# finish_layer0: deeper software pipeline across the sync, tensor, scalar and vector engines

A Trainium2 kernel in raw Bass, reviewed for correctness before it was run.

## The reference

~~~python
import numpy as np
import jax
import jax.numpy as jnp
def _softmax(x, axis=-1):
    return jax.nn.softmax(x, axis=axis)
def _gelu(x):
    return jax.nn.gelu(x, approximate=True)
def _silu(x):
    return jax.nn.silu(x)
def _sigmoid(x):
    return jax.nn.sigmoid(x)
def _layernorm(x, axis=-1, eps=1e-5):
    m = jnp.mean(x, axis=axis, keepdims=True)
    v = jnp.var(x, axis=axis, keepdims=True)
    return (x - m) / jnp.sqrt(v + eps)
def _scatter_add(tgt, idx, src, axis=0):
    return tgt.at[idx].add(src)
def _segment_sum(src, seg, n):
    return jax.ops.segment_sum(src, seg, n)
kernel_name = 'mk_conv_preact_d2_conv_nhwc64_2f6f09'
def setup_inputs(seed: int = 0):
    np.random.seed(seed)
    _w = jnp.asarray
    def _rec_inputs():
        import jax
        import jax.numpy as jnp
        _gk = jax.random.key(seed)
        x = -0.0003929 + 0.9999 * jax.random.normal(jax.random.fold_in(_gk, 1), (1, 512, 512, 64), jnp.float32)
        return x
    x = _rec_inputs()
    def _L0_conv_setup():
        import jax, jax.numpy as jnp
        import numpy as np
        B, L, D, H = (1, 512, 64, 64)
        EPS = 1e-05
        def _ln(x, w, b):
            mu = jnp.mean(x, axis=-1, keepdims=True)
            var = jnp.var(x, axis=-1, keepdims=True)
            return (x - mu) * jax.lax.rsqrt(var + EPS) * w + b
        key = jax.random.key(seed)
        ks = jax.random.split(key, 16)
        s = 0.02
        return {'x': jax.random.normal(ks[0], (B, L, L, D), dtype=jnp.float32), 'sequence_mask': jax.random.randint(ks[1], (B, L), 0, 2, dtype=jnp.int32), 'norm_w': jnp.ones((D,), jnp.float32), 'norm_b': jnp.zeros((D,), jnp.float32), 'left_w': jax.random.normal(ks[2], (D, H), jnp.float32) * s, 'left_b': jnp.zeros((H,), jnp.float32), 'right_w': jax.random.normal(ks[3], (D, H), jnp.float32) * s, 'right_b': jnp.zeros((H,), jnp.float32), 'lgate_w': jax.random.normal(ks[4], (D, H), jnp.float32) * s, 'lgate_b': jnp.ones((H,), jnp.float32), 'rgate_w': jax.random.normal(ks[5], (D, H), jnp.float32) * s, 'rgate_b': jnp.ones((H,), jnp.float32), 'ogate_w': jax.random.normal(ks[6], (D, D), jnp.float32) * s, 'ogate_b': jnp.ones((D,), jnp.float32), 'onorm_w': jnp.ones((H,), jnp.float32), 'onorm_b': jnp.zeros((H,), jnp.float32), 'out_w': jax.random.normal(ks[7], (H, D), jnp.float32) * s, 'out_b': jnp.zeros((D,), jnp.float32)}
    _L0_conv_all = _L0_conv_setup()
    _L0_conv_in = {k: v for k, v in _L0_conv_all.items() if k in ('sequence_mask', 'norm_w', 'norm_b', 'left_w', 'left_b', 'right_w', 'right_b', 'lgate_w', 'lgate_b', 'rgate_w', 'rgate_b', 'ogate_w', 'ogate_b', 'onorm_w', 'onorm_b', 'out_w', 'out_b', )}
    del _L0_conv_all
    def _L1_conv_setup():
        import jax, jax.numpy as jnp
        import numpy as np
        MODES = 12
        IN_C = 64
        OUT_C = 64
        key = jax.random.key(seed)
        k1, k2, k3 = jax.random.split(key, 3)
        x = jax.random.normal(k1, (8, 256, 256, IN_C), dtype=jnp.float32)
        w_real = jax.random.normal(k2, (IN_C, OUT_C, MODES, MODES), dtype=jnp.float32) * 0.01
        w_imag = jax.random.normal(k3, (IN_C, OUT_C, MODES, MODES), dtype=jnp.float32) * 0.01
        return {'x': x, 'w_real': w_real, 'w_imag': w_imag}
    _L1_conv_all = _L1_conv_setup()
    _L1_conv_in = {k: v for k, v in _L1_conv_all.items() if k in ('w_real', 'w_imag', )}
    del _L1_conv_all
    return {
        "x": x,
        "L0_conv_sequence_mask": _L0_conv_in["sequence_mask"],
        "L0_conv_norm_w": _L0_conv_in["norm_w"],
        "L0_conv_norm_b": _L0_conv_in["norm_b"],
        "L0_conv_left_w": _L0_conv_in["left_w"],
        "L0_conv_left_b": _L0_conv_in["left_b"],
        "L0_conv_right_w": _L0_conv_in["right_w"],
        "L0_conv_right_b": _L0_conv_in["right_b"],
        "L0_conv_lgate_w": _L0_conv_in["lgate_w"],
        "L0_conv_lgate_b": _L0_conv_in["lgate_b"],
        "L0_conv_rgate_w": _L0_conv_in["rgate_w"],
        "L0_conv_rgate_b": _L0_conv_in["rgate_b"],
        "L0_conv_ogate_w": _L0_conv_in["ogate_w"],
        "L0_conv_ogate_b": _L0_conv_in["ogate_b"],
        "L0_conv_onorm_w": _L0_conv_in["onorm_w"],
        "L0_conv_onorm_b": _L0_conv_in["onorm_b"],
        "L0_conv_out_w": _L0_conv_in["out_w"],
        "L0_conv_out_b": _L0_conv_in["out_b"],
        "L1_conv_w_real": _L1_conv_in["w_real"],
        "L1_conv_w_imag": _L1_conv_in["w_imag"],
    }
def reference(x, L0_conv_sequence_mask, L0_conv_norm_w, L0_conv_norm_b, L0_conv_left_w, L0_conv_left_b, L0_conv_right_w, L0_conv_right_b, L0_conv_lgate_w, L0_conv_lgate_b, L0_conv_rgate_w, L0_conv_rgate_b, L0_conv_ogate_w, L0_conv_ogate_b, L0_conv_onorm_w, L0_conv_onorm_b, L0_conv_out_w, L0_conv_out_b, L1_conv_w_real, L1_conv_w_imag):
    import jax
    import jax.numpy as jnp
    def _L0_conv_ref(x, sequence_mask, norm_w, norm_b, left_w, left_b, right_w, right_b, lgate_w, lgate_b, rgate_w, rgate_b, ogate_w, ogate_b, onorm_w, onorm_b, out_w, out_b):
        import jax, jax.numpy as jnp
        import numpy as np
        B, L, D, H = (1, 512, 64, 64)
        EPS = 1e-05
        def _ln(x, w, b):
            mu = jnp.mean(x, axis=-1, keepdims=True)
            var = jnp.var(x, axis=-1, keepdims=True)
            return (x - mu) * jax.lax.rsqrt(var + EPS) * w + b
        xn = _ln(x, norm_w, norm_b)
        left = xn @ left_w + left_b
        right = xn @ right_w + right_b
        m = sequence_mask.astype(xn.dtype)
        mask = (m[:, :, None] * m[:, None, :])[..., None]
        left = left * mask
        right = right * mask
        left = left * jax.nn.sigmoid(xn @ lgate_w + lgate_b)
        right = right * jax.nn.sigmoid(xn @ rgate_w + rgate_b)
        out_gate = jax.nn.sigmoid(xn @ ogate_w + ogate_b)
        out = jnp.einsum('bkjd,bkid->bijd', left, right)
        out = _ln(out, onorm_w, onorm_b)
        out = out @ out_w + out_b
        return out * out_gate
    def _L1_conv_ref(x, w_real, w_imag):
        import jax, jax.numpy as jnp
        import numpy as np
        MODES = 12
        IN_C = 64
        OUT_C = 64
        xc = jnp.transpose(x, (0, 3, 1, 2)).astype(jnp.complex64)
        x_ft = jnp.fft.fft2(xc, axes=(-2, -1))
        x_ft = x_ft[:, :, :MODES, :MODES]
        w = w_real + 1j * w_imag
        out_ft = jnp.einsum('bcmn,comn->bomn', x_ft, w)
        B = x.shape[0]
        H, W = (x.shape[1], x.shape[2])
        out_full = jnp.zeros((B, OUT_C, H, W), dtype=jnp.complex64)
        out_full = out_full.at[:, :, :MODES, :MODES].set(out_ft)
        out = jnp.fft.ifft2(out_full, axes=(-2, -1))
        return jnp.transpose(jnp.real(out), (0, 2, 3, 1))
    def _gn(v, G=32, eps=1e-5):
        B_, H_, W_, C_ = v.shape
        g = v.reshape(B_, H_, W_, G, C_ // G)
        m = jnp.mean(g, axis=(1, 2, 4), keepdims=True)
        s = jnp.var(g, axis=(1, 2, 4), keepdims=True)
        return ((g - m) / jnp.sqrt(s + eps)).reshape(v.shape)
    def _ln_c(v, eps=1e-6):
        m = jnp.mean(v, axis=-1, keepdims=True)
        s = jnp.var(v, axis=-1, keepdims=True)
        return (v - m) / jnp.sqrt(s + eps)
    def _ln_t(v, eps=1e-5):
        m = jnp.mean(v, axis=-1, keepdims=True)
        s = jnp.var(v, axis=-1, keepdims=True)
        return (v - m) / jnp.sqrt(s + eps)
    def _to_tokens(v):
        B_, H_, W_, C_ = v.shape
        return v.reshape(B_, H_ * W_, C_)
    def _from_tokens(t, like):
        return t.reshape(like.shape)
    x = x + _L0_conv_ref(_gn(x), L0_conv_sequence_mask, L0_conv_norm_w, L0_conv_norm_b, L0_conv_left_w, L0_conv_left_b, L0_conv_right_w, L0_conv_right_b, L0_conv_lgate_w, L0_conv_lgate_b, L0_conv_rgate_w, L0_conv_rgate_b, L0_conv_ogate_w, L0_conv_ogate_b, L0_conv_onorm_w, L0_conv_onorm_b, L0_conv_out_w, L0_conv_out_b)
    x = x + _L1_conv_ref(_gn(x), L1_conv_w_real, L1_conv_w_imag)
    return x
_drawn_inputs = setup_inputs
def setup_inputs(seed=0):
    import zlib
    import numpy as np
    out = dict(_drawn_inputs(seed))
    spreads = {'L0_conv_norm_w': (1.0, 0.6),
     'L0_conv_norm_b': (0.0, 0.603),
     'L0_conv_left_b': (0.0, 0.537),
     'L0_conv_right_b': (0.0, 0.731),
     'L0_conv_lgate_b': (1.0, 0.6),
     'L0_conv_rgate_b': (1.0, 0.6),
     'L0_conv_ogate_b': (1.0, 0.6),
     'L0_conv_onorm_w': (1.0, 0.6),
     'L0_conv_onorm_b': (0.0, 0.686),
     'L0_conv_out_b': (0.0, 0.1)}
    factors = {'L0_conv_left_w': 4.187,
     'L0_conv_right_w': 3.934,
     'L0_conv_lgate_w': 23.353,
     'L0_conv_rgate_w': 31.853,
     'L0_conv_ogate_w': 8.0,
     'L1_conv_w_real': 8.0,
     'L1_conv_w_imag': 42.002}
    for name, (base, spread) in spreads.items():
        noise = np.random.default_rng([zlib.crc32(name.encode()), seed]).standard_normal(out[name].shape)
        drawn = base * np.exp(spread * noise) if base else spread * noise
        out[name] = jnp.asarray(drawn.astype(out[name].dtype))
    for name, factor in factors.items():
        out[name] = (out[name] * factor).astype(out[name].dtype)
    return out
~~~

## The kernel before

This version passed the check below.

Parts that the change does not touch are left out, as marked.

~~~python
from contextlib import ExitStack
import numpy as np
import concourse.bass as bass
from concourse import mybir
F32 = mybir.dt.float32
BF16 = mybir.dt.bfloat16
I32 = mybir.dt.int32
ALU = mybir.AluOpType
ACT = mybir.ActivationFunctionType
AX = mybir.AxisListType
P = 128
L = 512
C = 64
G = 32
CG = C // G
MODES = 12
M2 = 2 * MODES
TOK = L * L
TR = 8
NT = L // TR
UN = TR // 2
WT = L // P
H = L // 2
EPS = 1e-5
DMA = 16
STATS_T = 256
NCHUNK = TOK // (P * STATS_T)
# ... lines 28 to 51 left out
class Tools:
    def __init__(self, nc, ctx, phase):
        self.nc, self.ctx, self.phase = nc, ctx, phase
    def sb(self, name, shape, dt=F32):
        return self.ctx.enter_context(self.nc.sbuf_tensor(f"{self.phase}_{name}", shape, dt))
    def ps(self, name, shape):
        n = int(np.prod(shape[1:]))
        banks = -(-n // 512)
        whole = self.ctx.enter_context(self.nc.psum_tensor(f"{self.phase}_{name}_ps", [shape[0], banks * 512], F32))
# ... lines 61 to 65 left out
    def sem(self, name):
        return self.ctx.enter_context(self.nc.semaphore(f"{self.phase}_{name}"))
def chained(eng, sem, start=0):
    n = [start]
    def link(instruction):
        n[0] += 1
        instruction.then_inc(sem, 1)
        eng.wait_ge(sem, n[0])
    return link
def statistics_of_x(nc, x, keep):
    with ExitStack() as ctx:
        t = Tools(nc, ctx, "st")
        xc = [t.sb(f"x{b}", [P, STATS_T, C]) for b in range(2)]
# ... lines 79 to 96 left out
        def _(sp):
            for b in range(2):
                sp.dma_start(xc[b][:, :, :], x_v[b]).then_inc(loaded[b], DMA)
            with sp.Fori(1, NCHUNK // 2) as j:
                for b in range(2):
                    sp.wait_ge(chunk_done, 2 * j + b - 1)
                    sp.dma_start(xc[b][:, :, :], x_v[2 * j + b]).then_inc(loaded[b], DMA)
        @block.vector
        def _(dve):
            with dve.Fori(0, NCHUNK // 2) as j:
                for b in range(2):
                    dve.wait_ge(loaded[b], DMA * j + DMA)
# ... lines 109 to 134 left out
def prepare(nc, ins, tab, keep):
    with ExitStack() as ctx:
        t = Tools(nc, ctx, "pr")
        names = ["left", "lgate", "right", "rgate", "ogate"]
# ... lines 139 to 178 left out
        root_ready = t.sem("root_ready")
        loads = []
        for i, n in enumerate(names):
            for h in range(2):
                loads.append((w_raw[h * C:(h + 1) * C, i, :], ins[f"L0_conv_{n}_w"]))
        for h in range(2):
            rows = slice(h * C, (h + 1) * C)
            def col(v):
                return v.rearrange("(c o) -> c o", o=1)
            loads.append((nw[rows, :], col(ins["L0_conv_norm_w"])))
            loads.append((nb[rows, :], col(ins["L0_conv_norm_b"])))
            loads.append((onw[rows, :], col(ins["L0_conv_onorm_w"])))
            loads.append((ow[rows, :], ins["L0_conv_out_w"]))
            for i, n in enumerate(names[:4]):
                loads.append((bias_in[rows, i:i + 1], col(ins[f"L0_conv_{n}_b"])))
        loads.append((onb[:, :], ins["L0_conv_onorm_b"].rearrange("(c o) -> c o", o=1)))
        loads.append((row_in[:, 0, :], ins["L0_conv_ogate_b"].rearrange("(o c) -> o c", o=1)))
        loads.append((row_in[:, 1, :], ins["L0_conv_out_b"].rearrange("(o c) -> o c", o=1)))
        loads.append((mask_col[:, :], ins["L0_conv_sequence_mask"].rearrange("a (p t) -> (a p) t", t=WT)))
        loads.append((mask_row[:, :], ins["L0_conv_sequence_mask"]))
        loads.append((centre[:, :], tab["t_centre"]))
        loads.append((select[:, :, :], tab["t_select"]))
        loads.append((keep.ident[:, :], tab["t_ident"]))
        loads.append((keep.basis[:, :, :], tab["t_basis"]))
        loads.append((keep.inverse[:, :], tab["t_inverse"]))
        loads.append((keep.average[:, :], tab["t_average"]))
        loads.append((keep.pair[:, :], tab["t_pair"]))
        block = ctx.enter_context(nc.Block())
        @block.sync
        def _(sp):
            for dst, src in loads:
                sp.dma_start(dst, src).then_inc(loaded, DMA)
        @block.gpsimd
# ... lines 212 to 224 left out
        def _(pe):
            pe.wait_ge(loaded, DMA * len(loads))
            pe.wait_ge(scaled_ready, 1)
            pe.matmul(w_ps[:, :, :], centre[:, :], w_scaled[:, :, :], start=True, stop=True)
# ... lines 229 to 233 left out
            pe.wait_ge(pool_set, 7)
            pe.matmul(c_ps[:, :], onb_wide[:, :], ow[0:C, :], start=True, stop=False)
            pe.matmul(c_ps[:, :], ones_row[:, :], row_in[:, 1, :], start=False, stop=True)
            pe.wait_ge(row_ready, 1)
            pe.matmul(m_ps[:, :], ones_row[:, :], maskf_row[:, :], start=True, stop=True).then_inc(products, 1)
        @block.vector
        def _(dve):
            link = chained(dve, step)
            dve.wait_ge(loaded, DMA * len(loads))
            dve.wait_ge(pool_set, 7)
            dve.tensor_scalar(ow_scaled[:, :], ow[:, :], onw[:, 0:1], None, ALU.mult)
# ... lines 245 to 285 left out
def project(nc, x, left_d, right_d, gate_d, keep):
    with ExitStack() as ctx:
        t = Tools(nc, ctx, "pj")
        xt = [t.sb(f"x{b}", [P, TR, WT, C]) for b in range(2)]
# ... lines 290 to 329 left out
        block = ctx.enter_context(nc.Block())
        def tiles(eng, body):
            for n in range(2):
                body(n, n, 0)
            with eng.Fori(1, NT // 2 - 1) as j:
                for b in range(2):
                    body(2 * j + b, b, j)
            for b in range(2):
                body(NT - 2 + b, b, NT // 2 - 1)
        def is_first(n):
            return isinstance(n, int) and n < 2
        def has_next(n):
            return not (isinstance(n, int) and n == NT - 1)
        @block.sync
        def _(sp):
            for b in range(2):
                sp.dma_start(xt[b][:, :, :, :], x_v[b]).then_inc(x_loaded[b], DMA)
            def body(n, b, j):
                if not (isinstance(n, int) and n >= NT - 2):
                    sp.wait_ge(xt_ready, UN * n + UN)
                    sp.dma_start(xt[b][:, :, :, :], x_v[n + 2]).then_inc(x_loaded[b], DMA)
# ... lines 351 to 356 left out
            for b in range(2):
                for s in range(2):
                    sp.wait_ge(stored[s][b], DMA * (NT // 2))
                sp.wait_ge(stored[2][b], DMA * (NT // 2))
        @block.tensor
        def _(pe):
# ... lines 363 to 372 left out
            def statistics(n, q, b):
                pe.wait_ge(gn_ready, UN * n + q + 1)
                if q == 0 and not (isinstance(n, int) and n == 0):
                    pe.wait_ge(small, 5 * n - 4)
                for k in range(WT):
# ... lines 378 to 383 left out
            def rs_transpose(n):
                pe.wait_ge(rs_ready, n + 1)
                if not (isinstance(n, int) and n == 0):
                    pe.wait_ge(parts_ready, 5 * n)
                pe.transpose(st_ps[0:32, 64:64 + P], rs[:, :], keep.ident[:, :]).then_inc(rst_ready, 1)
# ... lines 389 to 404 left out
            def right(n, q):
                side(n, q, 1)
                pe.wait_ge(g_done, UN * n + q)
                pe.matmul(g_ps[:, :], keep.ones_bf[:, :], keep.gbias3[:, :], start=True, stop=False)
                for k in range(WT):
                    at = H * (k // 2) + k % 2
                    last = pe.matmul(g_ps[:, P * k:P * k + P], xn[q % 2][:, at:at + H - 1:2], keep.w_bd[:, 4, :],
                                     start=False, stop=(k == WT - 1))
                last.then_inc(g_ready, 1)
            for q in range(UN):
# ... lines 415 to 451 left out
        def _(act):
            def normalise(n, q, b):
                act.wait_ge(xt_ready, UN * n + q + 1)
                if not is_first(n):
                    act.wait_ge(xn_ready, UN * (n - 2) + q + 1)
                act.activation(gn[b][:, q, :], x_ps[:, :], ACT.Identity, bias=keep.gn_shift[:, 0:1],
                               scale=keep.gn_scale[:, 0:1])
                if not (isinstance(n, int) and n == 0 and q < 2):
                    act.wait_ge(st_ready, UN * n + q - 1)
                act.activation(sq[q % 2][:, :], x_ps[:, :], ACT.Square, bias=keep.gn_shift[:, 0:1],
# ... lines 462 to 466 left out
            def gate(n, q, b, j):
                act.wait_ge(g_ready, UN * n + q + 1)
                if q == 0 and not is_first(n):
                    act.wait_ge(stored[2][b], DMA * j)
                act.activation(gout[b][:, 2 * q:2 * q + 2, :, :].rearrange("p r t c -> p (r t c)"),
# ... lines 472 to 474 left out
            def body(n, b, j):
# ... lines 476 to 479 left out
                for q in range(UN):
                    sigmoid(n, q, 0)
                    if nxt and q < 2:
                        normalise(m, 2 * q + 1, c)
                    sigmoid(n, q, 1)
                    gate(n, q, b, j)
                    if nxt and q == 0:
                        normalise(m, 2, c)
            tiles(act, body)
        @block.gpsimd
        def _(pool):
            pool.memset(power[:, :], -0.5).then_inc(power_set, 1)
            pool.wait_ge(power_set, 1)
            def body(n, b, j):
                pool.wait_ge(small, 5 * n + 5)
                if not (isinstance(n, int) and n == 0):
                    pool.wait_ge(rst_ready, n)
                pool.tensor_tensor(rs[:, :], var_eps[:, :], power[:, :], ALU.pow).then_inc(rs_ready, 1)
            tiles(pool, body)
        @block.vector
        def _(dve):
            def small_chain(n):
                dve.wait_ge(st_ready, UN * n + UN)
                if not (isinstance(n, int) and n == 0):
                    dve.wait_ge(rs_ready, n)
                dve.tensor_copy(st[:, :], st_ps[:, 0:64]).then_inc(small, 1)
# ... lines 506 to 524 left out
            def normal(n, q, b):
                dve.wait_ge(bc_ready, UN * n + q + 1)
                if not (isinstance(n, int) and n == 0 and q < 2):
                    dve.wait_ge(g_ready, UN * n + q - 1)
                dve.tensor_tensor(xn[q % 2][:, :], rs_ps[:, :], gn[b][:, q, :], ALU.mult).then_inc(xn_ready, 1)
            def value(n, q, s, b, j):
                dve.wait_ge(sig_ready[s], UN * n + q + 1)
                dve.wait_ge(val_ready[s], UN * n + q + 1)
                if q == 0 and not is_first(n):
                    dve.wait_ge(stored[s][b], DMA * j)
                dve.scalar_tensor_tensor(out=out[s][b][:, q, :], in0=proj_ps[s][0][:, :],
# ... lines 536 to 540 left out
            def body(n, b, j):
                nxt = has_next(n)
                for q in range(UN):
                    if q < UN - 1:
                        normal(n, q + 1, b)
                    value(n, q, 0, b, j)
                    if q == UN - 1 and nxt:
                        split(n + 1, 1 - b)
                    value(n, q, 1, b, j)
                    if q == 1 and nxt:
                        small_chain(n + 1)
                    if q == UN - 1 and nxt:
                        normal(n + 1, 0, 1 - b)
            tiles(dve, body)
def contract(nc, left_d, right_d, mixed_d, keep):
    with ExitStack() as ctx:
        t = Tools(nc, ctx, "ct")
        lt = [t.sb(f"l{b}", [P, 2, WT, H]) for b in range(2)]
# ... lines 559 to 570 left out
        block = ctx.enter_context(nc.Block())
        def channels(eng, body):
            for n in range(2):
                body(n, n, 0)
            with eng.Fori(1, C // 2 - 1) as j:
                for b in range(2):
                    body(2 * j + b, b, j)
            for b in range(2):
                body(C - 2 + b, b, C // 2 - 1)
        def flat(tile):
            return tile[:, :, :, :].rearrange("p e t j -> p e (t j)")
        def is_first(n):
            return isinstance(n, int) and n < 2
        @block.sync
        def _(sp):
# ... lines 586 to 588 left out
            def body(n, b, j):
                more = not (isinstance(n, int) and n >= C - 2)
                if more:
                    sp.wait_ge(masked, n + 1)
# ... lines 593 to 602 left out
        def _(pe):
            def body(n, b, j):
                pe.wait_ge(r_loaded[b], DMA * j + DMA)
                pe.wait_ge(masked, n + 1)
                for i in range(WT):
                    if not is_first(n):
                        pe.wait_ge(out_dve if i % 2 == 0 else out_act, 2 * n - 3 + i // 2)
                    for k in range(WT):
# ... lines 611 to 616 left out
        def _(act):
            def mask(n, b, j):
                act.wait_ge(l_loaded[b], DMA * j + DMA)
                if not is_first(n):
                    act.wait_ge(summed, WT * n - WT)
                for k in range(WT):
# ... lines 623 to 625 left out
            def body(n, b, j):
                if not (isinstance(n, int) and n == C - 1):
                    mask(n + 1, 1 - b, j + b)
                if not is_first(n):
                    act.wait_ge(stored[b], DMA * j)
                for i in (1, 3):
                    act.wait_ge(summed, WT * n + i + 1)
                    act.activation(om[b][:, :, i, :], acc[b][i].rearrange("p (e j) -> p e j", e=2), ACT.Copy).then_inc(out_act, 1)
            channels(act, body)
        @block.vector
        def _(dve):
            def body(n, b, j):
                if not is_first(n):
                    dve.wait_ge(stored[b], DMA * j)
                for i in (0, 2):
                    dve.wait_ge(summed, WT * n + i + 1)
                    dve.tensor_copy(om[b][:, :, i, :], acc[b][i].rearrange("p (e j) -> p e j", e=2)).then_inc(out_dve, 1)
            channels(dve, body)
def finish_layer0(nc, x, mixed_d, gate_d, x1_d, fourier_d, keep):
    with ExitStack() as ctx:
        t = Tools(nc, ctx, "fi")
        xt = [t.sb(f"x{b}", [P, TR, WT, C]) for b in range(2)]
        x1 = [t.sb(f"x1{b}", [P, TR, WT, C]) for b in range(2)]
        gt = [t.sb(f"g{b}", [P, TR, WT, C]) for b in range(2)]
        mt = [t.sb(f"m{b}", [P, TR, H]) for b in range(2)]
        mt_sq = t.sb("m_sq", [P, TR, H])
        yt = [t.sb(f"y{b}", [P, TR, WT, C]) for b in range(2)]
        x1_sq = t.sb("x1_sq", [P, TR, WT, C])
        four = [t.sb(f"four{b}", [M2, TR, C]) for b in range(2)]
        st = t.sb("st", [P, 64])
        mean_sq = t.sb("mean_sq", [P, 32])
        var = t.sb("var", [P, 32])
        var_m = t.sb("var_m", [P, 32])
        var_eps = t.sb("var_eps", [P, 32])
        power = t.sb("power", [P, 32])
        rs = t.sb("rs", [P, 32])
        scale = [t.sb(f"scale{b}", [P, 32]) for b in range(2)]
        y_ps = [t.ps(f"y{k}", [P, L]) for k in range(2)]
        st_ps = t.ps("st", [P, 512])
        f_ps = t.ps("f", [M2, TR * C])
        ss_ps = t.ps("ss", [P, 512])
        m_loaded = [t.sem(f"m_loaded{b}") for b in range(2)]
        x_loaded = [t.sem(f"x_loaded{b}") for b in range(2)]
        g_loaded = [t.sem(f"g_loaded{b}") for b in range(2)]
        x1_stored = [t.sem(f"x1_stored{b}") for b in range(2)]
        f_stored = [t.sem(f"f_stored{b}") for b in range(2)]
        sq_ready = t.sem("sq_ready")
        st_ready = t.sem("st_ready")
        small = t.sem("small")
        power_set = t.sem("power_set")
        rs_ready = t.sem("rs_ready")
        y_ready = t.sem("y_ready")
        y_scaled = t.sem("y_scaled")
        y_shifted = t.sem("y_shifted")
        y_gated = t.sem("y_gated")
        x1_ready = t.sem("x1_ready")
        x1_sq_ready = t.sem("x1_sq_ready")
        f_ready = t.sem("f_ready")
        f_copied = t.sem("f_copied")
        ss_done = t.sem("ss_done")
        ss_copied = t.sem("ss_copied")
        x_v = x.rearrange("a (n r) (p t) c -> (a n) p r t c", r=TR, t=WT)
        x1_v = x1_d.rearrange("(n r) (p t) c -> n p r t c", r=TR, t=WT)
        g_v = gate_d.rearrange("(n r) (p t) c -> n p r t c", r=TR, t=WT)
        m_v = mixed_d.rearrange("e d (n r) j -> n (e d) r j", r=TR)
        f_v = fourier_d.rearrange("m (n r) c -> n m r c", r=TR)
        block = ctx.enter_context(nc.Block())
        def tiles(eng, body):
            for n in range(2):
                body(n, n, 0)
            with eng.Fori(1, NT // 2 - 1) as j:
                for b in range(2):
                    body(2 * j + b, b, j)
            for b in range(2):
                body(NT - 2 + b, b, NT // 2 - 1)
        def is_first(n):
            return isinstance(n, int) and n < 2
        def is_zero(n):
            return isinstance(n, int) and n == 0
        def has_next(n):
            return not (isinstance(n, int) and n == NT - 1)
        @block.sync
        def _(sp):
            def loads(n, b):
                sp.dma_start(mt[b][:, :, :], m_v[n]).then_inc(m_loaded[b], DMA)
                sp.dma_start(gt[b][:, :, :, :], g_v[n]).then_inc(g_loaded[b], DMA)
                sp.dma_start(xt[b][:, :, :, :], x_v[n]).then_inc(x_loaded[b], DMA)
            for b in range(2):
                loads(b, b)
            def body(n, b, j):
                sp.wait_ge(x1_ready, n + 1)
                if not (isinstance(n, int) and n >= NT - 2):
                    loads(n + 2, b)
                sp.dma_start(x1_v[n], x1[b][:, :, :, :]).then_inc(x1_stored[b], DMA)
                sp.wait_ge(f_copied, n + 1)
                sp.dma_start(f_v[n], four[b][:, :, :]).then_inc(f_stored[b], DMA)
            tiles(sp, body)
            for b in range(2):
                sp.wait_ge(x1_stored[b], DMA * (NT // 2))
                sp.wait_ge(f_stored[b], DMA * (NT // 2))
        @block.tensor
        def _(pe):
            def statistics(n, b, j):
                pe.wait_ge(m_loaded[b], DMA * j + DMA)
                pe.wait_ge(sq_ready, n + 1)
                if not is_zero(n):
                    pe.wait_ge(small, 5 * n - 4)
                for r in range(TR):
                    for k in range(2):
                        c = WT * r + 2 * k
                        pe.matmul(st_ps[:, c:c + 2], mt[b][:, r, k:H:2], keep.average[:, :], start=True, stop=True)
                        last = pe.matmul(st_ps[:, 32 + c:34 + c], mt_sq[:, r, k:H:2], keep.average[:, :],
                                         start=True, stop=True)
                last.then_inc(st_ready, 1)
            def output(n, q, b):
                if not (is_zero(n) and q < 2):
                    pe.wait_ge(y_scaled, UN * n + q - 1)
                for k in range(WT):
                    last = pe.matmul(y_ps[q % 2][:, P * k:P * k + P], mt[b][:, 2 * q + k // 2, k % 2:H:2], keep.w2_bd[:, :],
                                     start=True, stop=True)
                last.then_inc(y_ready, 1)
            def transform(n, b):
                pe.wait_ge(x1_ready, n + 1)
                if not is_zero(n):
                    pe.wait_ge(f_copied, n)
                for k in range(WT):
                    last = pe.matmul(f_ps[:, :].rearrange("m (r c) -> m r c", c=C), keep.basis[:, k, :],
                                     x1[b][:, :, k, :], start=(k == 0), stop=(k == WT - 1))
                last.then_inc(f_ready, 1)
                pe.wait_ge(x1_sq_ready, n + 1)
                for r in range(TR):
                    for k in range(0, WT, 2):
                        first = is_zero(n) and r == 0 and k == 0
                        final = isinstance(n, int) and n == NT - 1 and r == TR - 1 and k == WT - 2
                        last = pe.matmul(ss_ps[:, 0:1], x1_sq[:, r, k:k + 2, :].rearrange("p t c -> p (t c)"), keep.ones_col[:, 0:1],
                                         start=first, stop=final, skip_group_check=True)
                last.then_inc(ss_done, 1)
            statistics(0, 0, 0)
            def body(n, b, j):
                output(n, 0, b)
                output(n, 1, b)
                if has_next(n):
                    statistics(n + 1, 1 - b, j + b)
                output(n, 2, b)
                output(n, 3, b)
                if not is_zero(n):
                    transform(n - 1, 1 - b)
            tiles(pe, body)
            transform(NT - 1, 1)
        @block.scalar
        def _(act):
            def square(n, b, j):
                act.wait_ge(m_loaded[b], DMA * j + DMA)
                if not is_zero(n):
                    act.wait_ge(st_ready, n)
                act.activation(mt_sq[:, :, :], mt[b][:, :, :], ACT.Square).then_inc(sq_ready, 1)
            def result(n, b, j):
                act.wait_ge(x1_ready, n + 1)
                if not is_zero(n):
                    act.wait_ge(ss_done, n)
                act.activation(x1_sq[:, :, :, :], x1[b][:, :, :, :], ACT.Square).then_inc(x1_sq_ready, 1)
                act.wait_ge(f_ready, n + 1)
                if not is_first(n):
                    act.wait_ge(f_stored[b], DMA * j)
                act.activation(four[b][:, :, :], f_ps[:, :].rearrange("m (r c) -> m r c", c=C),
                               ACT.Copy).then_inc(f_copied, 1)
            square(0, 0, 0)
            def body(n, b, j):
                if has_next(n):
                    square(n + 1, 1 - b, j + b)
                if not is_zero(n):
                    result(n - 1, 1 - b, j - 1 + b)
            tiles(act, body)
            result(NT - 1, 1, NT // 2 - 1)
        @block.gpsimd
        def _(pool):
            pool.memset(power[:, :], -0.5).then_inc(power_set, 1)
            pool.wait_ge(power_set, 1)
            def token_scale(n, b):
                pool.wait_ge(small, 5 * n + 5)
                pool.tensor_tensor(rs[:, :], var_eps[:, :], power[:, :], ALU.pow).then_inc(rs_ready, 1)
                pool.wait_ge(rs_ready, 2 * n + 1)
                if not is_first(n):
                    pool.wait_ge(y_scaled, UN * n - UN)
                pool.tensor_tensor(scale[b][:, :], rs[:, :], keep.mask_tok[:, bass.ts(n, 32)],
                                   ALU.mult).then_inc(rs_ready, 1)
            token_scale(0, 0)
            def body(n, b, j):
                if has_next(n):
                    token_scale(n + 1, 1 - b)
                pool.wait_ge(y_scaled, UN * n + UN)
                y3 = yt[b][:, :, :, :].rearrange("p r t c -> p (r t) c")
                pool.tensor_tensor(y3, y3, keep.c_row[:, :].unsqueeze(1).to_broadcast([P, TR * WT, C]),
                                   ALU.add).then_inc(y_shifted, 1)
            tiles(pool, body)
        @block.vector
        def _(dve):
            def small_chain(n):
                dve.wait_ge(st_ready, n + 1)
                if not is_zero(n):
                    dve.wait_ge(rs_ready, 2 * n)
                dve.tensor_copy(st[:, :], st_ps[:, 0:64]).then_inc(small, 1)
                dve.wait_ge(small, 5 * n + 1)
                dve.tensor_tensor(mean_sq[:, :], st[:, 0:32], st[:, 0:32], ALU.mult).then_inc(small, 1)
                dve.wait_ge(small, 5 * n + 2)
                dve.tensor_tensor(var[:, :], st[:, 32:64], mean_sq[:, :], ALU.subtract).then_inc(small, 1)
                dve.wait_ge(small, 5 * n + 3)
                dve.scalar_tensor_tensor(out=var_m[:, :], in0=var[:, :], scalar=0.0,
                                         in1=keep.mask_tok_sq[:, bass.ts(n, 32)], op0=ALU.max,
                                         op1=ALU.mult).then_inc(small, 1)
                dve.wait_ge(small, 5 * n + 4)
                dve.tensor_scalar(var_eps[:, :], var_m[:, :], EPS, None, ALU.add).then_inc(small, 1)
            def scaled(n, q, b):
                dve.wait_ge(y_ready, UN * n + q + 1)
                if q == 0:
                    dve.wait_ge(rs_ready, 2 * n + 2)
                dve.tensor_tensor(yt[b][:, 2 * q:2 * q + 2, :, :].rearrange("p r t c -> p (r t) c"),
                                  y_ps[q % 2].rearrange("p (t c) -> p t c", c=C),
                                  scale[b][:, 2 * WT * q:2 * WT * q + 2 * WT].unsqueeze(2).to_broadcast([P, 2 * WT, C]),
                                  ALU.mult).then_inc(y_scaled, 1)
            def finish(n, b, j):
                dve.wait_ge(y_shifted, n + 1)
                dve.wait_ge(g_loaded[b], DMA * j + DMA)
                dve.tensor_tensor(yt[b][:, :, :, :], yt[b][:, :, :, :], gt[b][:, :, :, :],
                                  ALU.mult).then_inc(y_gated, 1)
                dve.wait_ge(y_gated, n + 1)
                dve.wait_ge(x_loaded[b], DMA * j + DMA)
                if not is_first(n):
                    dve.wait_ge(x1_stored[b], DMA * j)
                    dve.wait_ge(x1_sq_ready, n - 1)
                    dve.wait_ge(f_ready, n - 1)
                dve.tensor_tensor(x1[b][:, :, :, :], yt[b][:, :, :, :], xt[b][:, :, :, :],
                                  ALU.add).then_inc(x1_ready, 1)
            small_chain(0)
            def body(n, b, j):
                scaled(n, 0, b)
                scaled(n, 1, b)
                if has_next(n):
                    small_chain(n + 1)
                scaled(n, 2, b)
                scaled(n, 3, b)
                finish(n, b, j)
            tiles(dve, body)
            dve.wait_ge(ss_done, NT)
            dve.tensor_copy(keep.sum_sq[:, :], ss_ps[:, 0:1]).then_inc(ss_copied, 1)
def spectral(nc, fourier_d, w_real, w_imag, keep):
    with ExitStack() as ctx:
        t = Tools(nc, ctx, "sp")
        rows = t.sb("rows", [P, M2, WT, C])
        w = t.sb("w", [P, C, MODES, MODES])
        four = t.sb("four", [C, M2, M2])
        xr = t.sb("xr", [C, MODES, MODES])
        xi = t.sb("xi", [C, MODES, MODES])
        xm = t.sb("xm", [P, MODES * MODES, 2])
        mean_in = t.sb("mean_in", [C, 1])
        sq_in = t.sb("sq_in", [P, 1])
        sums = t.sb("sums", [C, 2])
        v = t.sb("v", [C, 8])
        root = t.sb("root", [C, 1])
        fold = t.sb("fold", [P, C])
        z = t.sb("z", [C, MODES * MODES, 2])
        q = t.sb("q", [C, M2, M2])
        f_ps = t.ps("f", [C, 2, 512])
        s_ps = t.ps("s", [C, 512])
        z_ps = t.ps("z", [C, MODES * MODES, 2])
        q_ps = t.ps("q", [M2, 3, 8, C])
        loaded = t.sem("loaded")
        step = t.sem("step")
        f_ready = t.sem("f_ready")
        sums_in = t.sem("sums_in")
        sums_ready = t.sem("sums_ready")
        root_in = t.sem("root_in")
        root_ready = t.sem("root_ready")
        x_ready = t.sem("x_ready")
        z_ready = t.sem("z_ready")
        q_in = t.sem("q_in")
        q_ready = t.sem("q_ready")
        block = ctx.enter_context(nc.Block())
        NM = MODES
        @block.sync
        def _(sp):
            sp.dma_start(rows[:, :, :, :], fourier_d.rearrange("m (p t) c -> p m t c", t=WT)).then_inc(loaded, DMA)
            sp.dma_start(w[0:C, :, :, :], w_real).then_inc(loaded, DMA)
            sp.dma_start(w[C:P, :, :, :], w_imag).then_inc(loaded, DMA)
            for h in range(2):
                sp.dma_start(fold[h * C:(h + 1) * C, :], keep.pair_d).then_inc(loaded, DMA)
        @block.tensor
        def _(pe):
            pe.wait_ge(loaded, 5 * DMA)
            for n in range(M2):
                for k in range(WT):
                    last = pe.matmul(f_ps[:, n // NM, M2 * (n % NM):M2 * (n % NM) + M2],
                                     rows[:, n, k, :],
                                     keep.basis[:, k, :], start=(k == 0), stop=(k == WT - 1))
            last.then_inc(f_ready, 1)
            pe.wait_ge(sums_in, 1)
            pe.matmul(s_ps[:, 0:1], fold[0:C, :], mean_in[:, :], start=True, stop=True)
            pe.matmul(s_ps[:, 1:2], fold[:, :], sq_in[:, :], start=True, stop=True).then_inc(sums_ready, 1)
            pe.wait_ge(x_ready, 1)
            for n in range(NM):
                for m in range(NM):
                    last = pe.matmul(z_ps[:, n * NM + m, :], w[:, :, m, n], xm[:, n * NM + m, :],
                                     start=True, stop=True)
            last.then_inc(z_ready, 1)
# ... lines 930 to 973 left out
def finish_layer1(nc, x1_d, out, keep):
    with ExitStack() as ctx:
        t = Tools(nc, ctx, "la")
        col = t.sb("col", [P, L, C])
# ... lines 978 to 985 left out
        col_act = t.sem("col_act")
        y_ready = t.sem("y_ready")
        y_done = t.sem("y_done")
        x_v = x1_d.rearrange("(n r) (p t) c -> n p r t c", r=TR, t=WT)
        o_v = out.rearrange("a (n r) (p t) c -> (a n) p r t c", r=TR, t=WT)
        block = ctx.enter_context(nc.Block())
        def tiles(eng, body):
            for n in range(2):
                body(n, n, 0)
            with eng.Fori(1, NT // 2 - 1) as j:
                for b in range(2):
                    body(2 * j + b, b, j)
            for b in range(2):
                body(NT - 2 + b, b, NT // 2 - 1)
        def is_first(n):
            return isinstance(n, int) and n < 2
        @block.sync
        def _(sp):
            for b in range(2):
                sp.dma_start(xt[b][:, :, :, :], x_v[b]).then_inc(loaded[b], DMA)
            def body(n, b, j):
                sp.wait_ge(y_done, WT * n + WT)
                if not (isinstance(n, int) and n >= NT - 2):
                    sp.dma_start(xt[b][:, :, :, :], x_v[n + 2]).then_inc(loaded[b], DMA)
                sp.dma_start(o_v[n], yo[b][:, :, :, :]).then_inc(stored[b], DMA)
            tiles(sp, body)
            for b in range(2):
                sp.wait_ge(stored[b], DMA * (NT // 2))
        @block.tensor
        def _(pe):
# ... lines 1016 to 1022 left out
            def body(n, b, j):
                for k in range(WT):
                    if not is_first(n):
                        pe.wait_ge(y_done, WT * (n - 2) + k + 1)
                    pe.matmul(ps[WT * b + k][:, :], keep.inverse[:, k:L:WT],
                              col[:, bass.ts(n, TR), :].rearrange("m r c -> m (r c)"),
                              start=True, stop=True).then_inc(y_ready, 1)
            tiles(pe, body)
        @block.gpsimd
# ... lines 1032 to 1041 left out
        def _(dve):
# ... lines 1043 to 1048 left out
            def body(n, b, j):
                dve.wait_ge(loaded[b], DMA * j + DMA)
                if not is_first(n):
                    dve.wait_ge(stored[b], DMA * j)
                for k in range(WT):
                    dve.wait_ge(y_ready, WT * n + k + 1)
                    dve.tensor_tensor(yo[b][:, :, k, :], ps[WT * b + k][:, :].rearrange("p (r c) -> p r c", c=C),
                                      xt[b][:, :, k, :], ALU.add).then_inc(y_done, 1)
# ... lines 1057 to 1059 left out
def program(nc, ins, tab, out):
    x = ins["x"]
    left_d = nc.dram_tensor("left_d", [2, C, L, H], F32, kind="Internal").ap()
    right_d = nc.dram_tensor("right_d", [2, C, L, H], F32, kind="Internal").ap()
    mixed_d = nc.dram_tensor("mixed_d", [2, C, L, H], F32, kind="Internal").ap()
    gate_d = nc.dram_tensor("gate_d", [L, L, C], F32, kind="Internal").ap()
    x1_d = nc.dram_tensor("x1_d", [L, L, C], F32, kind="Internal").ap()
    fourier_d = nc.dram_tensor("fourier_d", [M2, L, C], F32, kind="Internal").ap()
    with ExitStack() as ctx:
        t = Tools(nc, ctx, "keep")
        k = Keep()
# ... lines 1071 to 1088 left out
        k.mask_sq = t.sb("mask_sq", [P, WT])
        k.mask_tok = t.sb("mask_tok", [P, NT * 32])
        k.mask_tok_sq = t.sb("mask_tok_sq", [P, NT * 32])
        k.sum_sq = t.sb("sum_sq", [P, 1])
        k.spectrum = t.sb("spectrum", [M2, C, M2])
# ... lines 1094 to 1100 left out
def kernel(**inputs):
    import concourse.bacc as bacc
    from concourse.bass_utils import run_bass_kernel_spmd
    nc = bacc.Bacc("TRN2", target_bir_lowering=False, num_devices=1)
    arrays, ins, tab = {}, {}, {}
    for name, value in inputs.items():
        a = np.ascontiguousarray(value)
        arrays[f"in_{name}"] = a
        ins[name] = nc.dram_tensor(f"in_{name}", a.shape, mybir.dt.from_np(a.dtype), kind="ExternalInput").ap()
    for name, a in host_tables().items():
        a = np.ascontiguousarray(a)
        arrays[name] = a
        tab[name] = nc.dram_tensor(name, a.shape, mybir.dt.from_np(a.dtype), kind="ExternalInput").ap()
    out = nc.dram_tensor("out_0", (1, L, L, C), F32, kind="ExternalOutput").ap()
# ... lines 1115 to 1118 left out
~~~

## The change

The change skews the per-tile stages of `finish_layer0` so that no engine stalls on a result of the tile it has just handled. The vector engine runs `finish` one tile late, and the tensor and scalar engines run `transform` and `result` two tiles late. The sync engine reloads `mt` as soon as the last output matmul has read it, and reloads `gt` and `xt` after `x1` is made. Four tiles instead of two are peeled from the loop, so that the special cases of the first tiles still meet integer indices.

~~~diff
--- before.py
+++ after.py
@@ -690,11 +690,11 @@
         m_v = mixed_d.rearrange("e d (n r) j -> n (e d) r j", r=TR)
         f_v = fourier_d.rearrange("m (n r) c -> n m r c", r=TR)
         block = ctx.enter_context(nc.Block())
         def tiles(eng, body):
-            for n in range(2):
-                body(n, n, 0)
-            with eng.Fori(1, NT // 2 - 1) as j:
+            for n in range(4):
+                body(n, n % 2, n // 2)
+            with eng.Fori(2, NT // 2 - 1) as j:
                 for b in range(2):
                     body(2 * j + b, b, j)
             for b in range(2):
                 body(NT - 2 + b, b, NT // 2 - 1)
@@ -705,22 +705,36 @@
         def has_next(n):
             return not (isinstance(n, int) and n == NT - 1)
         @block.sync
         def _(sp):
-            def loads(n, b):
+            def load_mixed(n, b):
                 sp.dma_start(mt[b][:, :, :], m_v[n]).then_inc(m_loaded[b], DMA)
+            def load_rest(n, b):
                 sp.dma_start(gt[b][:, :, :, :], g_v[n]).then_inc(g_loaded[b], DMA)
                 sp.dma_start(xt[b][:, :, :, :], x_v[n]).then_inc(x_loaded[b], DMA)
             for b in range(2):
-                loads(b, b)
-            def body(n, b, j):
+                load_mixed(b, b)
+                load_rest(b, b)
+            def stores(n, b, load):
                 sp.wait_ge(x1_ready, n + 1)
-                if not (isinstance(n, int) and n >= NT - 2):
-                    loads(n + 2, b)
+                if load:
+                    load_rest(n + 2, b)
                 sp.dma_start(x1_v[n], x1[b][:, :, :, :]).then_inc(x1_stored[b], DMA)
+            def store_rows(n, b):
                 sp.wait_ge(f_copied, n + 1)
                 sp.dma_start(f_v[n], four[b][:, :, :]).then_inc(f_stored[b], DMA)
+            def body(n, b, j):
+                if not (isinstance(n, int) and n >= NT - 2):
+                    sp.wait_ge(y_ready, UN * n + UN)
+                    load_mixed(n + 2, b)
+                if not is_zero(n):
+                    stores(n - 1, 1 - b, load=not (isinstance(n, int) and n >= NT - 1))
+                if not is_first(n):
+                    store_rows(n - 2, b)
             tiles(sp, body)
+            stores(NT - 1, 1, load=False)
+            for n in range(NT - 2, NT):
+                store_rows(n, n % 2)
             for b in range(2):
                 sp.wait_ge(x1_stored[b], DMA * (NT // 2))
                 sp.wait_ge(f_stored[b], DMA * (NT // 2))
         @block.tensor
@@ -767,12 +781,13 @@
                 if has_next(n):
                     statistics(n + 1, 1 - b, j + b)
                 output(n, 2, b)
                 output(n, 3, b)
-                if not is_zero(n):
-                    transform(n - 1, 1 - b)
+                if not is_first(n):
+                    transform(n - 2, b)
             tiles(pe, body)
-            transform(NT - 1, 1)
+            for n in range(NT - 2, NT):
+                transform(n, n % 2)
         @block.scalar
         def _(act):
             def square(n, b, j):
                 act.wait_ge(m_loaded[b], DMA * j + DMA)
@@ -792,12 +807,13 @@
             square(0, 0, 0)
             def body(n, b, j):
                 if has_next(n):
                     square(n + 1, 1 - b, j + b)
-                if not is_zero(n):
-                    result(n - 1, 1 - b, j - 1 + b)
+                if not is_first(n):
+                    result(n - 2, b, j - 1)
             tiles(act, body)
-            result(NT - 1, 1, NT // 2 - 1)
+            for n in range(NT - 2, NT):
+                result(n, n % 2, NT // 2 - 1)
         @block.gpsimd
         def _(pool):
             pool.memset(power[:, :], -0.5).then_inc(power_set, 1)
             pool.wait_ge(power_set, 1)
@@ -863,10 +879,12 @@
                 if has_next(n):
                     small_chain(n + 1)
                 scaled(n, 2, b)
                 scaled(n, 3, b)
-                finish(n, b, j)
+                if not is_zero(n):
+                    finish(n - 1, 1 - b, j - 1 + b)
             tiles(dve, body)
+            finish(NT - 1, 1, NT // 2 - 1)
             dve.wait_ge(ss_done, NT)
             dve.tensor_copy(keep.sum_sq[:, :], ss_ps[:, 0:1]).then_inc(ss_copied, 1)
 def spectral(nc, fourier_d, w_real, w_imag, keep):
     with ExitStack() as ctx:
~~~

## The check

The check is the build for the chip, then a run in the instruction-level simulator with its race detector on. The run must end, and the outputs must be finite and agree with the reference within bounds. The ways it can end:

A. it passes
B. a data race: two accesses to the same memory (SBUF, PSUM or DRAM) that nothing orders, a PSUM bank conflict among them
C. a semaphore race: a wait that different increments can meet, or an increment or clear that is not ordered with a wait and can change what the wait sees
D. deadlock or hang: instructions wait on each other for ever, whether the build finds the cycle, the simulator stops, or the run times out
E. NaN or inf turns up in an output or on the way
F. wrong values: finite, but they differ from the reference by more than the check allows
G. a read of memory that was never written or still holds another tile's data, or an access out of bounds
H. the build refuses the kernel: no space, an operand or instruction that the hardware rules do not allow, or a check of the builder such as low-precision accumulation
I. the chip stops the program with an error

## The review, before the run

NT = 64 and UN = 4. The peel covers n = 0..3, the loop j = 2..30 covers n = 4..61, and the tail covers n = 62 and 63.

**Loads and stores.**
- `load_mixed(n + 2, b)` waits for `y_ready >= 4n+4`. `output(n, 3)` follows `statistics(n)` on the tensor engine, and `statistics(n)` waited for `sq_ready >= n+1`. All readers of `mt[b]` are therefore done.
- `load_rest(n+1, 1-b)` follows `x1_ready >= n`, so `finish(n-1)` has read `gt` and `xt`.
- The tail loads tile 63 exactly once: its `mt` in body 61, its `gt` and `xt` in body 62. The flag `n >= NT - 1` is right.
- Every per-buffer DMA semaphore has been waited for before its next DMA starts. Each buffer gets 32 stores, which matches the final `DMA * (NT // 2)`.

**Indices.**
- `finish(n - 1, 1 - b, j - 1 + b)` and `result(n - 2, b, j - 1)` carry the right trip number for both parities.
- `transform(0)` runs in peeled body 2, so `start=first` still fires once. `transform(63)` supplies `stop`.
- The loop's first `result` is tile 2 and waits for `f_stored[0] >= 16`, which is correct.
- `x1_v[n - 1]` and `f_v[n - 2]` stay non-negative, at 3 and 2 on the first loop trip.

**Other buffers.**
- `x1[b]` is rewritten only after `x1_stored`, `x1_sq_ready >= n-1` and `f_ready >= n-1`.
- `x1_sq` is held by `ss_done`, `f_ps` by `f_copied`, and `four[b]` by `f_stored`.
- `st_ps`, `y_ps` and `scale` keep their old guards. The PSUM tiles keep separate banks.

**Deadlock.** In body n the tensor engine needs `mt` of tile n+1, loaded in sync body n-1. It also needs `finish(n-2)`, which ends vector body n-1. `result(n-2)` needs `transform(n-2)`, whose needs from the scalar engine are the square issued just before and, after tile 0, the `f_copied` of the tile before. The drain calls run in tile order. No cycle appears.

**Least trusted place: `yt[b]` on the vector engine.** Vector body n-1 now ends with `finish(n-2)`. Its last instruction reads `yt[b]` in `dve.tensor_tensor(x1[b]..., yt[b]..., xt[b]..., ALU.add).then_inc(x1_ready, 1)`. The next vector instruction is `scaled(n, 0, b)`, which writes `yt[b][:, 0:2]`.

With n = 4, the add of tile 2 reads `yt[0]` and increments `x1_ready` to 3. Then `scaled(4, 0, 0)` waits for two things:
- `y_ready >= 17` is `output(4, 0)`. The tensor engine's preceding body ended with `transform(1)`, which proves only `x1_ready >= 2`.
- `rs_ready >= 10` is `token_scale(4)`. It depends on `small_chain(4)` and `y_scaled >= 12`, and both come before that add.

Neither proves that the add has completed. The vector engine waits on `y_gated` for the multiply, but never on `x1_ready`.

The old order did close this. Tensor body n-1 ran `transform(n-2)`, which waited for `x1_ready >= n-1`, and only then issued `output(n, 0)`. The wait on `y_ready` thus carried the add's completion. Moving `transform` two tiles back removes that link, and two `yt` buffers leave no tile of slack.

Only vector program order remains. The Trainium skill, "VectorE: DVE Perf Modes", warns that the engine's drain is no visibility fence for a same-engine read after write. This case is a write after a read. In-order streaming probably keeps the values right, so wrong numbers are unlikely. The open question is whether the race detector accepts bare program order here. This phase's visible vector code waits on its own semaphores (`small`, `y_gated`) for each read after write. In the old version the other same-engine reuses, such as `rs` on gpsimd, were closed by semaphores too. A `dve.wait_ge(x1_ready, n - 1)` before `scaled(n, 0, b)` would restore the order.

**Numerics.** Operations and accumulation order are unchanged.

Chances: A 41%, B 48%, C 2%, D 3%, E 1%, F 1%, G 1%, H 3%, I 0%.

Forecast: B.

## The result

The version failed with a data race.

~~~text
RaceCondition: Single-core race (core 0)
WRITE(fi_y0) without proper synchronization with prior op READ(fi_y0) which is DVE instruction #1828, but this WRITE is only synchronized with DVE instructions through #1827.
Prior Instruction I-4032 : DVE TensorTensor wait:S[fi_x_loaded0]>=16 out=[dt.float32@fi_x10_set:[[2048, 128], [1, 2048]]] in=[dt.float32@fi_y0_set:[[2048, 128], [1, 2048]], dt.float32@fi_x0_set:[[2048, 128], [1, 2048]]] op=AluOpType.add  update:S[fi_x1_ready]++1
Current Instruction I-4035 : DVE TensorTensor wait:S[fi_rs_ready]>=6 out=[dt.float32@fi_y0_set:[[2048, 128], [1, 512]]] in=[dt.float32@fi_y0_ps_set:[[512, 128], [1, 512]], dt.float32@fi_scale0_set:[[32, 128], [1, 8], [0, 64]]] op=AluOpType.mult  update:S[fi_y_scaled]++1
~~~

## The repair

A later version passed the same check. Against the failing version:

~~~diff
--- before.py
+++ after.py
@@ -849,18 +849,20 @@
                 dve.scalar_tensor_tensor(out=var_m[:, :], in0=var[:, :], scalar=0.0,
                                          in1=keep.mask_tok_sq[:, bass.ts(n, 32)], op0=ALU.max,
                                          op1=ALU.mult).then_inc(small, 1)
                 dve.wait_ge(small, 5 * n + 4)
                 dve.tensor_scalar(var_eps[:, :], var_m[:, :], EPS, None, ALU.add).then_inc(small, 1)
             def scaled(n, q, b):
                 dve.wait_ge(y_ready, UN * n + q + 1)
                 if q == 0:
                     dve.wait_ge(rs_ready, 2 * n + 2)
+                    if not is_first(n):
+                        dve.wait_ge(x1_ready, n - 1)
                 dve.tensor_tensor(yt[b][:, 2 * q:2 * q + 2, :, :].rearrange("p r t c -> p (r t) c"),
                                   y_ps[q % 2].rearrange("p (t c) -> p t c", c=C),
                                   scale[b][:, 2 * WT * q:2 * WT * q + 2 * WT].unsqueeze(2).to_broadcast([P, 2 * WT, C]),
                                   ALU.mult).then_inc(y_scaled, 1)
             def finish(n, b, j):
                 dve.wait_ge(y_shifted, n + 1)
                 dve.wait_ge(g_loaded[b], DMA * j + DMA)
                 dve.tensor_tensor(yt[b][:, :, :, :], yt[b][:, :, :, :], gt[b][:, :, :, :],
                                   ALU.mult).then_inc(y_gated, 1)
~~~

## Why

**Which accesses.** The tool pairs two vector-engine instructions. The reader adds `fi_y0` and `fi_x0` into `fi_x10`, waits for `fi_x_loaded0` at 16 and increments `fi_x1_ready`. That is the last instruction of `finish(0, 0, 0)`, since `DMA * j + DMA` with j = 0 is 16. The writer multiplies `fi_y0_ps` by `fi_scale0` into the first 512 columns of `fi_y0` and waits for `fi_rs_ready` at 6. That is `scaled(2, 0, 0)`, since `2 * n + 2` with n = 2 is 6.

**How they became neighbours.** After the change, vector body 1 ends with `finish(n - 1, 1 - b, j - 1 + b)`, which for n = 1, b = 1, j = 0 is `finish(0, 0, 0)`. Body 2 begins with `scaled(2, 0, 0)` on the same buffer. No vector instruction lies between them, only waits.

**What those waits prove.**
- `y_ready >= 9` is met by `output(2, 0)`, which waited for `y_scaled >= 7`, that is `scaled(1, 2)`. Peeled body 1 on the tensor engine ran no `transform`, so the tensor engine had not yet waited on `x1_ready` at all.
- `rs_ready >= 6` is met by `token_scale(2)`, which waited for `small >= 15` and `y_scaled >= 4`. `small_chain(2)` sits before `scaled(1, 2)` in vector body 1.

All of these come before the add. The last vector instruction known to be complete is the gating multiply, through `dve.wait_ge(y_gated, n + 1)`. This fits the message: ordered through #1827, while the reader is #1828. Matching #1827 with the multiply is an inference from code order.

**Why the old order was clean.** At least three paths led from the add of tile n-2 to `scaled(n, 0)`:
- `transform(n-2)` waited for `x1_ready >= n-1` and came before `output(n, 0)` on the tensor engine.
- The sync engine loaded `mt` of tile n only after `x1_ready >= n-1`, and `statistics(n)` waited for that load before `output(n, 0)`.
- The add came before `scaled(n-1, 2)` on the vector engine, and `output(n, 0)` waited for that. This path counts if completion of a later vector instruction covers earlier ones, as the word "through" suggests.

The change cut all three: `transform` moved a tile later, `load_mixed` now waits for `y_ready`, and `finish` now follows all four `scaled` calls of the next tile. Which path the detector had relied on is not shown.

**The repair.** It adds two lines to `scaled`: `if not is_first(n):` and `dve.wait_ge(x1_ready, n - 1)`, both under `q == 0`. Only `finish` increments `x1_ready`, once per tile, on the vector engine. When `scaled(n, 0)` is reached, `finish(0)` to `finish(n-2)` have been issued, which is n-1 increments. The wait is therefore met exactly when the add of tile n-2 completes.

For n = 2 it asks for 1, which is the reported reader. The later quarters follow the same wait in program order. Tiles 0 and 1 are the first users of their buffers and need no wait. It cannot block for ever on code order, because every increment it needs is issued earlier on the same engine.

This cures the missing order and does not merely hide it: the write cannot start before the read has signalled completion. The repair contains nothing unrelated, and it keeps the deeper pipeline. What the wait costs in time, and whether restoring one old path alone would also pass, is not run.

## On a chip

Harm on a chip is not shown. The Trainium skill, "VectorE: DVE Perf Modes", measures stale data for a same-engine read after write without a semaphore, but says nothing direct about a write after a read, which is the case here. Both instructions sit in one in-order vector queue and the older one starts reading at the columns the newer one overwrites, so wrong values look unlikely, though nothing shown rules them out.

## The review in hindsight

The review forecast B and named the buffer, the reader and the writer. The deciding step was listing what the two waits in `scaled(n, 0, b)` can prove and concluding "Neither proves that the add has completed." Its proposed `dve.wait_ge(x1_ready, n - 1)` is the wait that the repair adds.

Its account of the old order is incomplete. "Moving `transform` two tiles back removes that link" names one path only. The old `loads(n + 2, b)` sat behind `sp.wait_ge(x1_ready, n + 1)`, so the load of `mt` carried the same order. The old place of `finish`, before the next tile's `scaled` calls, gave a likely third path. The diff shows all of these being moved.

Its worked example used n = 4, while the first offending write is at n = 2, in the peeled part. There the tensor engine had not waited on `x1_ready` at all.

It left A at 41% because it could not tell whether the detector accepts program order on one engine. The run settles that for this pair: it does not.

## What to carry to other kernels

When a stage is moved later in a software pipeline, list for each reused buffer and each of its readers every path that told the next writer the reader had finished, and check whether one survives for each. Waits on other engines, and on loads that those engines gate, often carry such an order without naming the buffer. In this run the race detector did not accept bare program order on the vector engine for a write after a read. Check the peeled trips too, since a skipped stage there may remove a wait altogether.
